# A change to a kernel

A Trainium2 kernel in raw Bass. Each change is traced through the code before it is run; then its result is given, and at the end why.

## The inputs

From the reference program:

~~~python
kernel_name = 'mk_gnn_preln_d4_gnn_r64_7e463f'
~~~

The reference program's inputs, by name, type and shape:

~~~text
x: float32 [100000, 64]
src: int32 [25000]
dst: int32 [25000]
edge_attr_16: float32 [25000, 16]
edge_attr_32: float32 [25000, 32]
edge_weight: float32 [25000]
L0_gnn_W_msg1: float32 [80, 16]
L0_gnn_b_msg1: float32 [16]
L0_gnn_W_skip1: float32 [64, 16]
L0_gnn_b_skip1: float32 [16]
L0_gnn_W_msg2: float32 [32, 16]
L0_gnn_b_msg2: float32 [16]
L0_gnn_W_skip2: float32 [16, 16]
L0_gnn_b_skip2: float32 [16]
L0_gnn_W_lin3: float32 [16, 64]
L0_gnn_b_lin3: float32 [64]
L1_gnn_W1: float32 [64, 160]
L1_gnn_b1: float32 [64]
L1_gnn_W2: float32 [64, 64]
L1_gnn_b2: float32 [64]
L1_gnn_w_ih: float32 [192, 64]
L1_gnn_w_hh: float32 [192, 64]
L1_gnn_b_ih: float32 [192]
L1_gnn_b_hh: float32 [192]
L2_gnn_W: float32 [11, 64, 64]
L2_gnn_bias: float32 [64]
L3_gnn_t: float32 [1]
~~~

## The kernel

This version passes the check below. Parts that the changes do not touch are left out, as marked.

~~~python
from contextlib import ExitStack, nullcontext
from math import comb, factorial
import concourse.bass as bass
from concourse import mybir
F32 = mybir.dt.float32
I32 = mybir.dt.int32
U32 = mybir.dt.uint32
ALU = mybir.AluOpType
ACT = mybir.ActivationFunctionType
AX = mybir.AxisListType
P = 128
N, D, E = 100000, 64, 25000
TILES = -(-E // P)
EP = TILES * P
PAD = (1 << 17) - 1
DIGITS = [(0, 6), (6, 6), (12, 5)]
GROUP = 7
GROUPS = TILES // GROUP
NO_ROW = 1 << 20
assert N < PAD and GROUPS * GROUP == TILES and GROUPS % 2 == 0
BANK = 512
NP, NC = 125, 16
CHUNKS = N // (NP * NC)
assert CHUNKS % 2 == 0 and CHUNKS * NP * NC == N
class Stage:
# ... lines 26 to 29 left out
    def sb(self, name, shape, dt=F32):
        return self.ctx.enter_context(self.nc.sbuf_tensor(f"{self.name}_{name}", shape, dt))
# ... lines 32 to 36 left out
    def sem(self, name):
        self.sems.append(self.nc.alloc_semaphore(f"{self.name}_{name}"))
        return self.sems[-1]
# ... lines 40 to 46 left out
        eng.wait_ge(sem, value)
        if not isinstance(value, int):
            eng.sem_inc(self.passed, 1)
class Chain:
    def __init__(self, stage, eng, sem):
        self.stage, self.eng, self.sem, self.n, self.base = stage, eng, sem, 0, 0
    def link(self, ins):
        self.n += 1
        ins.then_inc(self.sem, 1)
        self.stage.gate(self.eng, self.sem, self.base + self.n)
def halves(eng, count, body):
    body(0, True, False)
    with eng.Fori(1, count - 1) as i:
        body(i, False, False)
    body(count - 1, False, True)
def identity(st, eng, tile, sem):
    eng.memset(tile[:, :], 0.0).then_inc(sem, 1)
    eng.wait_ge(sem, 1)
    eng.affine_select(out=tile[:, :], in_=tile[:, :], compare_op=ALU.not_equal, fill=1.0, base=0,
                      pattern=[[-1, P]], channel_multiplier=1).then_inc(sem, 1)
def zero_pieces(*tables):
    pieces = []
    for z in tables:
        flat = z.rearrange("n w -> (n w)")
        size, at = flat.shape[0], 0
        while at < size:
            part = min(size - at, P * 4096)
            lanes = P if part % P == 0 else 125
            assert part % lanes == 0
            pieces.append((flat[at:at + part].rearrange("(p n) -> p n", p=lanes), lanes, part // lanes))
            at += part
    return pieces
def scatter_rows(nc, index, rows, width, table, bound):
    def attach(st):
        slot_i = [st.sb(f"move_i{h}", [P, GROUP], U32) for h in (0, 1)]
        slot_r = [st.sb(f"move_r{h}", [P, GROUP, width]) for h in (0, 1)]
        filled, sent = st.sem("move_filled"), [st.sem(f"move_sent{h}") for h in (0, 1)]
        def run(pool):
            def body(i, first, last):
                for h in (0, 1):
                    if not first:
                        st.gate(pool, sent[h], i * (16 * GROUP))
                    g = (2 * i + h) * GROUP
                    pool.tensor_copy(slot_i[h][:, :], index[:, bass.ds(g, GROUP)])
                    pool.tensor_copy(slot_r[h][:, :, :], rows[:, bass.ds(g, GROUP), :]).then_inc(filled, 1)
                    st.gate(pool, filled, 2 * i + h + 1)
                    for j in range(GROUP):
                        pool.indirect_dma_start(
                            table, bass.IndirectOffsetOnAxis(ap=slot_i[h][:, j:j + 1], axis=0),
                            slot_r[h][:, j, :], None, bounds_check=bound, oob_is_err=False).then_inc(sent[h], 16)
            halves(pool, GROUPS // 2, body)
            for h in (0, 1):
# ... lines 99 to 104 stand in the diff
        slot_r = [st.sb(f"move_r{h}", [P, GROUP, width]) for h in (0, 1)]
        filled, got = st.sem("move_filled"), [st.sem(f"move_got{h}") for h in (0, 1)]
        half = GROUPS // 2
        def run(pool):
            def take(i, h):
                st.gate(pool, got[h], (i + 1) * (16 * GROUP))
                pool.tensor_copy(found[:, bass.ds((2 * i + h) * GROUP, GROUP), :], slot_r[h][:, :, :])
            def body(i, first, last):
                for h in (0, 1):
                    if not first:
                        take(i - 1, h)
                    pool.tensor_copy(slot_i[h][:, :], index[:, bass.ds((2 * i + h) * GROUP, GROUP)]).then_inc(filled, 1)
                    st.gate(pool, filled, 2 * i + h + 1)
                    for j in range(GROUP):
                        pool.indirect_dma_start(slot_r[h][:, j, :], None, table,
                                                bass.IndirectOffsetOnAxis(ap=slot_i[h][:, j:j + 1], axis=0)).then_inc(got[h], 16)
            halves(pool, half, body)
            for h in (0, 1):
                take(half - 1, h)
        return run
    return attach
class NextEdge:
    def __init__(self, st, nc):
        self.nc = nc
        self.up, self.wrap = st.sb("shift_up", [P, P]), st.sb("shift_wrap", [P, P])
        self.moved, self.wrapped = st.ps("next_moved", [P, TILES]), st.ps("next_wrapped", [P, TILES])
        self.const, self.done = st.sem("shift_consts"), st.sem("next_done")
    def pool(self, pool):
        for tile in (self.up, self.wrap):
            pool.memset(tile[:, :], 0.0).then_inc(self.const, 1)
        pool.wait_ge(self.const, 2)
        for tile, base in ((self.up, -1), (self.wrap, P - 1)):
            pool.affine_select(out=tile[:, :], in_=tile[:, :], compare_op=ALU.not_equal, fill=1.0, base=base,
                               pattern=[[-1, P]], channel_multiplier=1).then_inc(self.const, 1)
    def tensor(self, pe, value):
        pe.wait_ge(self.const, 4)
        self.nc.tensor.matmul(self.moved[:, :], self.up[:, :], value, start=True, stop=True)
        self.nc.tensor.matmul(self.wrapped[:, :], self.wrap[:, :], value, start=True, stop=True).then_inc(self.done, 1)
    def vector(self, ch, out):
        ch.eng.wait_ge(self.done, 1)
        ch.link(self.nc.vector.tensor_copy(out[:, :], self.moved[:, :]))
        ch.link(self.nc.vector.tensor_tensor(out[:, 0:TILES - 1], out[:, 0:TILES - 1], self.wrapped[:, 1:], ALU.add))
SRC, DST, WGT, EA16, EA32, REC = 0, 1, 2, 3, 19, 52
NARROW = 4
class Sort:
    def __init__(self, nc, name, width, key, ping, pong, inputs):
        self.nc, self.name, self.width, self.key, self.inputs = nc, name, width, key, inputs
        self.ctx = ExitStack()
        self.rec = self.ctx.enter_context(nc.sbuf_tensor(f"{name}_records", [P, TILES, width], F32))
# ... lines 154 to 159 stand in the diff
        shift, bits = DIGITS[n]
        bins_n = 1 << bits
        st = Stage(nc, f"{self.name}_ranks{n}")
        onehot = st.sb("onehot", [P, bins_n, TILES])
        count = st.sb("count", [P, bins_n, TILES])
        bins = st.sb("bins", [P, bins_n])
        digit_i = st.sb("digit_i", [P, TILES], I32)
        digit, rank = st.sb("digit", [P, TILES]), st.sb("rank", [P, TILES])
        inbin, base, upto = (st.sb(x, [P, bins_n]) for x in ("inbin", "base", "upto"))
        below, ones = st.sb("below", [P, P]), st.sb("ones", [P, P])
        zero = st.sb("zero", [P, 4096])
        sums = st.ps("sums", [P, 2 * bins_n])
        loaded, blank, consts, step, counted, summed, zeroed, cleared = (
            st.sem(x) for x in ("loaded", "blank", "consts", "step", "counted", "summed", "zeroed", "cleared"))
        rec_key = rec[:, :, key].bitcast(I32)
        full, rest = E // TILES, E % TILES
        wide = self.width == REC
        if n == 0:
            src, dst, weight, ea16, ea32 = self.inputs
            column = st.sb("column", [P, 3, TILES])
        block = st.block()
        @block.sync
        def _(sync):
# ... lines 183 to 189 stand in the diff
                sync.dma_start(to[full:full + 1, 0:rest], a[full * TILES:E].rearrange("(p t) -> p t", p=1)).then_inc(loaded, 16)
            if wide:
                for a, to in ((ea16, rec[:, :, EA16:EA16 + 16]), (ea32, rec[:, :, EA32:EA32 + 32])):
                    sync.dma_start(to[0:full, :, :], a[0:full * TILES, :].rearrange("(p t) w -> p t w", p=full)).then_inc(loaded, 16)
                    sync.dma_start(to[full:full + 1, 0:rest, :], a[full * TILES:E, :].rearrange("(p t) w -> p t w", p=1)).then_inc(loaded, 16)
        n_loads = 1 if n else 10 if wide else 6
        @block.scalar
# ... lines 197 to 209 stand in the diff
                      allow_small_or_imprecise_dtypes=True).then_inc(consts, 1)
            pool.memset(ones[:, :], 1.0).then_inc(consts, 1)
            pool.memset(below[:, :], 1.0).then_inc(consts, 1)
            pool.wait_ge(consts, 3)
            pool.affine_select(out=below[:, :], in_=below[:, :], compare_op=ALU.is_gt, fill=0.0, base=0,
                               pattern=[[1, P]], channel_multiplier=-1).then_inc(consts, 1)
            if zeroes:
                pool.memset(zero[:, :], 0.0).then_inc(zeroed, 1)
        @block.tensor
        def _(pe):
            pe.wait_ge(consts, 4)
            pe.wait_ge(counted, 1)
            nc.tensor.matmul(sums[:, 0:bins_n], below[:, :], inbin[:, :], start=True, stop=True)
            nc.tensor.matmul(sums[:, bins_n:], ones[:, :], inbin[:, :], start=True, stop=True).then_inc(summed, 1)
        @block.vector
        def _(dve):
            link = Chain(st, dve, step).link
            dve.wait_ge(consts, 4)
# ... lines 228 to 234 stand in the diff
                                         ALU.logical_shift_right, ALU.bitwise_and))
            link(nc.vector.tensor_copy(digit[:, :], digit_i[:, :]))
            link(nc.vector.tensor_tensor(onehot[:, :, :], digit[:, None, :].to_broadcast([P, bins_n, TILES]),
                                         bins[:, :, None].to_broadcast([P, bins_n, TILES]), ALU.is_equal))
            flat1 = onehot[:, :, :].rearrange("p b t -> p (b t)")
            flat2 = count[:, :, :].rearrange("p b t -> p (b t)")
            link(nc.vector.tensor_tensor_scan(flat2, flat1, flat1, 0.0, ALU.add, ALU.max))
            link(nc.vector.tensor_copy(upto[:, :], count[:, :, TILES - 1]))
            nc.vector.tensor_copy(inbin[:, 0:1], upto[:, 0:1])
            nc.vector.tensor_tensor(inbin[:, 1:], upto[:, 1:], upto[:, 0:bins_n - 1], ALU.subtract).then_inc(counted, 1)
            dve.wait_ge(summed, 1)
            link(nc.vector.tensor_tensor_scan(base[:, :], sums[:, bins_n:], bins[:, :], 0.0, ALU.add, ALU.bypass))
            link(nc.vector.tensor_tensor(base[:, :], base[:, :], sums[:, bins_n:], ALU.subtract))
            link(nc.vector.tensor_tensor(base[:, :], base[:, :], sums[:, 0:bins_n], ALU.add))
            link(nc.vector.tensor_tensor(base[:, 1:], base[:, 1:], upto[:, 0:bins_n - 1], ALU.subtract))
            link(nc.vector.tensor_tensor(count[:, :, :], count[:, :, :],
                                         base[:, :, None].to_broadcast([P, bins_n, TILES]), ALU.add))
            link(nc.vector.tensor_tensor(count[:, :, :], count[:, :, :], onehot[:, :, :], ALU.mult))
            link(nc.vector.tensor_reduce(rank[:, :], count[:, :, :].rearrange("p b t -> p t b"), AX.X, ALU.add))
            link(nc.vector.tensor_scalar(rank_i[:, :], rank[:, :], -1.0, None, ALU.add))
        st.close()
    def close(self):
        self.ctx.close()
def broadcast(vector, partitions):
    return vector.rearrange("(a n) -> a n", a=1).to_broadcast([partitions, vector.shape[0]])
def by_chunk(table):
    return table[0:N, :].rearrange("(p c j) w -> p c j w", p=NP, c=CHUNKS)
class Norm:
    def __init__(self, st, nc):
        self.st, self.nc = st, nc
        self.total = [st.sb(f"ln_total{h}", [NP, NC]) for h in (0, 1)]
        self.var = [st.sb(f"ln_var{h}", [NP, NC]) for h in (0, 1)]
        self.centred = [st.sb(f"ln_centred{h}", [NP, NC, D]) for h in (0, 1)]
        self.square = [st.sb(f"ln_square{h}", [NP, NC, D]) for h in (0, 1)]
        self.eps = st.sb("ln_eps", [NP, 1])
        self.is_centred, self.is_squared, self.is_var, self.is_std = (
            st.sem(f"ln_{x}") for x in ("centred", "squared", "var", "std"))
    def centre(self, ch, h, x):
        nc = self.nc
        ch.link(nc.vector.tensor_reduce(self.total[h][:, :], x, AX.X, ALU.add))
        ch.link(nc.vector.tensor_scalar(self.total[h][:, :], self.total[h][:, :], -1.0 / D, None, ALU.mult))
        return nc.vector.tensor_tensor(self.centred[h][:, :, :], x, per_node(self.total[h]), ALU.add).then_inc(self.is_centred, 1)
    def square_up(self, act, i, h):
        self.st.gate(act, self.is_centred, 2 * i + h + 1)
        self.nc.scalar.activation(self.square[h][:, :, :], self.centred[h][:, :, :], ACT.Square).then_inc(self.is_squared, 1)
    def variance(self, ch, i, h):
        self.st.gate(ch.eng, self.is_squared, 2 * i + h + 1)
        self.nc.vector.tensor_reduce(self.var[h][:, :], self.square[h][:, :, :], AX.X, ALU.add).then_inc(self.is_var, 1)
    def root(self, act, i, h):
        self.st.gate(act, self.is_var, 2 * i + h + 1)
        self.nc.scalar.activation(self.var[h][:, :], self.var[h][:, :], ACT.Sqrt, bias=self.eps[:, :],
                                  scale=1.0 / D).then_inc(self.is_std, 1)
# ... lines 287 to 326 left out
def node_stage(nc, name, part, beside, ins, outs, units, at_once, cols, weights, biases, setup):
    first_chunk, chunks = part
    st = Stage(nc, f"{name}_{first_chunk}")
    steps = units // at_once
    parts = [(k, n, table, w) for k, (tables, w) in ins.items() for n, table in enumerate(tables)]
# ... lines 332 to 341 left out
    loaded = [st.sem(f"loaded{h}") for h in (0, 1)]
    stored = {k: [st.sem(f"stored_{k}{h}") for h in (0, 1)] for k in outs}
    ready, moved, copied, done, used = (
        st.sem(x) for x in ("source_ready", "transposed", "copied", "multiplied", "product_used"))
    def arrived(eng, i, h):
        st.gate(eng, loaded[h], (i + 1) * (16 * len(parts)))
# ... lines 348 to 373 left out
    def _(sync):
# ... lines 375 to 381 left out
        def load(i, h):
# ... lines 383 to 387 left out
            for k, n, table, w in parts:
                sync.dma_start(tin[k][h][:, :, n * w:(n + 1) * w], by_chunk(table)[:, bass.ds(chunk + first_chunk, 1), :, :]
                               .rearrange("p c j w -> p (c j) w")).then_inc(loaded[h], 16)
        slots(sync, chunks, [(0, load)])
    @block.scalar
    def _(act):
# ... lines 394 to 406 left out
        def store(k):
            def f(i, h):
                st.gate(act, hook["written"][k][0], 2 * i + h + 1)
                act.dma_start(by_chunk(outs[k][0])[:, bass.ds(2 * i + h + first_chunk, 1), :, :].rearrange("p c j w -> p (c j) w"),
# ... lines 411 to 459 left out
def projection_stage(nc, name, part, beside, ins, p_table, q_table, w_msg, w_skip, b_skip, per_unit, normed):
    width = P // per_unit
    def setup(st, tin, tout, bias, arrived, writable, product, used, ready):
        hid = [st.sb(f"hidden{h}", [NP, NC, width]) for h in (0, 1)]
# ... lines 464 to 497 left out
    weights = [(k * width, k * 32 + c, a) for k in range(per_unit) for c, a in ((0, w_msg), (16, w_skip))]
# ... lines 499 to 504 left out
        before = [st.sb(f"before{h}", [NP, NC, D]) for h in (0, 1)]
# ... lines 506 to 532 left out
def order_stage(nc, name, table, key, other, meta, degree=None):
    st = Stage(nc, name)
# ... lines 535 to 541 left out
    loaded, zeroed, keyed, step, made, written = (
        st.sem(n) for n in ("loaded", "zeroed", "keyed", "step", "made", "written"))
    if degree is not None:
        words_a, key_a = st.sb("words_a", [P, TILES, NARROW]), st.sb("key_a", [P, TILES])
        after, deg, start, before = st.sb("after", [P, TILES]), st.sb("deg", [P, TILES]), st.sb("start", [P, 1]), st.sb("before", [1, P + 1])
# ... lines 547 to 551 left out
    rows = table[0:EP, :].rearrange("(t p) w -> p t w", p=P)
# ... lines 553 to 565 left out
    def _(sync):
        with nc.allow_non_contiguous_dma("a few words of each record"):
            sync.dma_start(words[:, :, :], rows[:, :, 0:NARROW]).then_inc(loaded, 16)
            if degree is not None:
                sync.dma_start(words_a[:, :, :], table[0:EP, 0:NARROW].rearrange("(p t) w -> p t w", p=P)).then_inc(loaded, 16)
# ... lines 571 to 590 left out
    def _(dve):
        ch = Chain(st, dve, step)
        dve.wait_ge(loaded, 16 if degree is None else 32)
# ... lines 594 to 629 left out
def by_group(table, g, lo, hi, group=GROUP):
    return table[bass.ds(g * (group * P), group * P), lo:hi].rearrange("(j p) w -> p j w", p=P)
def edge_features_stage(nc, by_dst, w_e1, w_e2, b1, b2, eaw1, eaw2, ea32t):
    st = Stage(nc, "edge_features")
# ... lines 634 to 645 left out
        st.sem(n) for n in ("zeroed", "const", "loaded_w", "packed", "turned", "copied", "multiplied", "added"))
    loaded, stored16, stored32 = ([st.sem(f"{n}{h}") for h in (0, 1)] for n in ("loaded", "stored16_", "stored32_"))
# ... lines 648 to 656 left out
    def _(sync):
# ... lines 658 to 663 left out
        def load(i, h):
            unless_first(sync, i, turned, 2 * i + h - 1)
            sync.dma_start(attr[h][:, :, :], by_group(by_dst, 2 * i + h, EA16, EA16 + 48)).then_inc(loaded[h], 16)
        slots(sync, GROUPS, [(0, load)])
    @block.tensor
    def _(pe):
# ... lines 670 to 684 left out
        slots(pe, GROUPS, [(0, turn), (1, multiply)])
    @block.scalar
    def _(act):
        def copy(i, h):
# ... lines 689 to 695 left out
            act.dma_start(ea32t[:, bass.ds(g * (GROUP * P), GROUP * P)], t32[h][:, :]).then_inc(stored32[h], 16)
# ... lines 697 to 701 left out
        slots(act, GROUPS, [(0, copy), (2, store)])
        for h in (0, 1):
            act.wait_ge(stored32[h], 16 * (GROUPS // 2))
            act.wait_ge(stored16[h], 32 * (GROUPS // 2))
    @block.vector
    def _(dve):
        dve.wait_ge(loaded_w, 16 * (2 * GROUP + 2))
        def pack(i, h):
            st.gate(dve, loaded[h], (i + 1) * 16)
# ... lines 711 to 720 left out
        slots(dve, GROUPS, [(0, pack), (2, add_bias)])
    st.close()
def edge_stage(nc, name, meta, gathers, gathered, width, setup, scatter=None, add=False):
    st = Stage(nc, name)
# ... lines 725 to 727 left out
    index = [st.sb(f"index{h}", [P, len(gathers), GROUP], U32) for h in (0, 1)]
    to = [st.sb(f"to{h}", [P, GROUP], U32) for h in (0, 1)]
    keyslot = [st.sb(f"keyslot{h}", [P, GROUP]) for h in (0, 1)]
    rows = [st.sb(f"rows{h}", [P, GROUP, gathered]) for h in (0, 1)]
    values = [st.sb(f"values{h}", [P, GROUP, width]) for h in (0, 1)]
    same = [st.sb(f"same{h}", [P, GROUP, P]) for h in (0, 1)]
    carry = [st.sb(f"carry{h}", [P, GROUP, P]) for h in (0, 1)]
    sums = [st.sb(f"sums{h}", [P, GROUP, width]) for h in (0, 1)]
# ... lines 736 to 738 left out
        st.sem(n) for n in ("const", "loaded_meta", "index_ready", "to_ready", "key_turned", "same_made",
                            "values_ready", "summed", "sum_copied", "posted", "cleared"))
    got = [st.sem(f"gathered{h}") for h in (0, 1)]
    put = [st.sem(f"scattered{h}") for h in (0, 1)]
    half = GROUPS // 2
    per = 16 * GROUP
    hook = setup(st, dict(m=m, rows=rows, values=values, sums=sums, got=got, values_ready=values_ready,
# ... lines 746 to 758 left out
    def _(pool):
# ... lines 760 to 763 left out
        def gather(i, h, first):
# ... lines 765 to 768 left out
            for n, (table, _, at, wd) in enumerate(gathers):
                for j in range(GROUP):
                    pool.indirect_dma_start(rows[h][:, j, at:at + wd], None, table,
                                            bass.IndirectOffsetOnAxis(ap=index[h][:, n, j:j + 1], axis=0)).then_inc(got[h], 16)
        def send(i, h):
# ... lines 774 to 779 left out
            for j in range(GROUP):
                at = bass.IndirectOffsetOnAxis(ap=to[h][:, j:j + 1], axis=0)
                if add:
                    pool.indirect_dma_start(scatter, at, hook["sent"][h][:, j, :], None, compute_op=ALU.add).then_inc(put[h], 16)
                else:
                    pool.indirect_dma_start(scatter, at, sums[h][:, j, :], None, bounds_check=N - 1,
                                            oob_is_err=False).then_inc(put[h], 16)
# ... lines 787 to 799 left out
    def _(pe):
# ... lines 801 to 812 left out
        def sum_up(i, h, first):
            g = 2 * i + h
            st.gate(pe, values_ready, g + 1)
            for j in range(GROUP):
# ... lines 817 to 820 left out
                nc.tensor.matmul(psum[b][:, 0:width], same[h][:, j, :], values[h][:, j, :], start=True, stop=False)
# ... lines 822 to 824 left out
                nc.tensor.matmul(psum[b][:, 0:width], carry[h][:, j, :], before, start=False, stop=True).then_inc(summed, 1)
# ... lines 826 to 844 left out
    def _(act):
        if "act_start" in hook:
            hook["act_start"](act)
        def body(i, first, last):
            for h in (0, 1):
# ... lines 850 to 863 left out
                for j in range(GROUP):
                    st.gate(act, summed, g * GROUP + j + 1)
                    nc.scalar.activation(sums[h][:, j, :], psum[(h * GROUP + j) % 2][:, 0:width], ACT.Copy).then_inc(copied, 1)
# ... lines 867 to 870 left out
    def _(dve):
# ... lines 872 to 874 left out
        def stage(i, h, first):
# ... lines 876 to 879 left out
            for n, (_, row, _, _) in enumerate(gathers):
                nc.vector.tensor_copy(index[h][:, n, :], mi[:, row, bass.ds(g * GROUP, GROUP)])
            nc.vector.tensor_copy(keyslot[h][:, :], m[:, KEY, bass.ds(g * GROUP, GROUP)]).then_inc(idx_ready, 1)
        def stage_to(i, h, first):
            if not first:
                st.gate(dve, put[h], i * per)
            nc.vector.tensor_copy(to[h][:, :], mi[:, LAST, bass.ds((2 * i + h) * GROUP, GROUP)]).then_inc(to_ready, 1)
        def compare(i, h, first):
# ... lines 888 to 892 left out
            for row, mat in ((KEY, same), (PREV, carry)):
                ins = nc.vector.tensor_tensor(mat[h][:, :, :], turned,
                                              m[:, row, bass.ds(g * GROUP, GROUP)].unsqueeze(2).to_broadcast([P, GROUP, P]),
# ... lines 896 to 920 left out
def conv_edges(nc, name, meta, p_table, eaw, agg):
    def setup(st, c):
# ... lines 923 to 928 left out
        def values(dve, i, h, first):
            st.gate(dve, c["got"][h], (i + 1) * c["per"])
            st.gate(dve, arrived[h], (i + 1) * 16)
            return nc.vector.tensor_tensor(c["values"][h][:, :, :], c["rows"][h][:, :, :], feat[h][:, :, :], ALU.add)
        return {"sync": sync, "values": values}
    edge_stage(nc, name, meta, [(p_table, OTHER, 0, 16)], 16, 16, setup, scatter=agg)
def message_edges(nc, meta, h_table, ea32t, w1t, b1, w2t, b2, agg):
    def setup(st, c):
# ... lines 937 to 953 left out
        def sync(eng, i, h, first):
            if not first:
                st.gate(eng, hidden, 2 * i - 1 + h)
            eng.dma_start(attr[h][:, :], ea32t[:, bass.ds((2 * i + h) * (GROUP * P), GROUP * P)]).then_inc(arrived[h], 16)
        def pe(eng, i, h, first):
# ... lines 959 to 962 left out
            for j in range(GROUP):
                ins = nc.tensor.transpose(pt[:, j * P:(j + 1) * P], c["rows"][h][:, j, :], c["ident"][:, :])
# ... lines 965 to 997 left out
def gru_stage(nc, part, beside, x1, h1, agg, w_iht, w_hht, b_ih, b_hh, x2, h2):
    def setup(st, tin, tout, bias, arrived, writable, product, used, ready):
# ... lines 1000 to 1002 left out
        rest = [st.sb(f"rest{h}", [NP, NC, D]) for h in (0, 1)]
# ... lines 1004 to 1012 left out
        def vector(ch):
# ... lines 1014 to 1029 left out
            def mix(i, h):
# ... lines 1031 to 1034 left out
                ch.link(nc.vector.tensor_tensor(new[h][:, :, :], new[h][:, :, :], rest[h][:, :, :], ALU.mult))
# ... lines 1036 to 1043 left out
        def scalar(act, copies):
            def open_gates(i, h):
# ... lines 1046 to 1048 left out
                nc.scalar.activation(rest[h][:, :, :], gates[h][:, :, D:2 * D], ACT.Sigmoid, scale=-1.0).then_inc(flipped, 1)
# ... lines 1050 to 1061 left out
def cheb_weights_stage(nc, w, taylor):
    st = Stage(nc, "cheb_weights")
    terms = w.shape[0]
    wk, v = st.sb("w", [D, terms, D]), st.sb("v", [D, terms, D])
    loaded, step, stored = st.sem("loaded"), st.sem("step"), st.sem("stored")
    block = st.block()
    @block.sync
    def _(sync):
        sync.dma_start(wk[:, :, :], w.rearrange("k i o -> i k o")).then_inc(loaded, 16)
# ... lines 1071 to 1074 left out
    def _(dve):
        ch = Chain(st, dve, step)
        dve.wait_ge(loaded, 16)
# ... lines 1078 to 1086 left out
def cheb_stage(nc, x2, h2, agg, info, w0, bias_, h3, out):
    def setup(st, tin, tout, bias, arrived, writable, product, used, ready):
# ... lines 1089 to 1097 left out
        def pool(ch):
            def prepare(i, h):
# ... lines 1100 to 1103 left out
                rates = rate[:, bass.ds((2 * i + h) * NC, NC)].unsqueeze(2).to_broadcast([NP, NC, D])
# ... lines 1105 to 1151 left out
LIST = 8
BODY = 2 * GROUP * P
BODIES = EP // BODY
FEW = 2
FINE = 2 * FEW * P
FINES = EP // FINE
NEST = 7
assert FINES % NEST == 0 and FINES * FINE == EP
ZERO_ROW = EP
# ... lines 1161 to 1170 left out
def link_stage(nc, name, source, info, bodies_in, meta, next_list, bodies_out):
    st = Stage(nc, name)
# ... lines 1173 to 1175 left out
        st.sb(n, [P, TILES]) for n in ("next", "dst", "same", "low", "last", "pos", "flag", "tmp", "rank"))
# ... lines 1177 to 1179 left out
    rec = st.sb("records", [P, TILES, LIST])
    blank = st.sb("blank", [P, TILES, LIST])
# ... lines 1182 to 1191 left out
    loaded, const, step, cleared, flagged, ranked, rooted, made, stored, keyed = (
        st.sem(n) for n in ("loaded", "const", "step", "cleared", "flagged", "ranked",
                            "rooted", "made", "stored", "keyed"))
    block = st.block()
    n_loads = 2
    given_rec = st.sb("given_records", [P, TILES, LIST])
    following = NextEdge(st, nc)
    def load(sync):
        rows = source[0:EP, :].rearrange("(t p) w -> p t w", p=P)
        sync.dma_start(given_rec[:, :, :], rows).then_inc(loaded, 16)
        sync.dma_start(given[:, :], bodies_in).then_inc(loaded, 16)
    def fill_and_store(sync):
        sync.dma_start(info.rearrange("(p n) w -> p n w", p=NP), blank_info[:, :, :]).then_inc(cleared, 16)
        if next_list is not None:
            sync.dma_start(next_list.rearrange("(t p) w -> p t w", p=P), blank[:, :, :]).then_inc(cleared, 16)
# ... lines 1207 to 1219 left out
    def _(pool):
# ... lines 1221 to 1224 left out
        pool.memset(blank[:, :, :], 0.0).then_inc(const, 1)
# ... lines 1226 to 1237 left out
        pool.memset(blank[:, :, 0:2], float(PAD)).then_inc(rooted, 1)
        pool.memset(blank[:, :, 4:5], float(ZERO_ROW)).then_inc(rooted, 1)
# ... lines 1240 to 1242 left out
        pool.wait_ge(loaded, 16 * n_loads)
        bodies = pool.value_load(given[0:1, 0:1], min_val=1, max_val=BODIES)
        pool.wait_ge(cleared, 16 if next_list is None else 32)
        for n in range(passes):
            def move(i):
                c = i + bodies * n
                for h in (0, 1):
                    st.gate(pool, staged[h], c + 1)
                    for j in range(GROUP):
                        at = bass.IndirectOffsetOnAxis(ap=slot_i[h][:, j:j + 1], axis=0)
                        if n == 0:
                            pool.indirect_dma_start(info, at, slot_2[h][:, j, :], None, bounds_check=N - 1,
                                                    oob_is_err=False).then_inc(moves[h], 16)
                        elif n == 1:
                            pool.indirect_dma_start(slot_2[h][:, j, :], None, info, at).then_inc(moves[h], 16)
                        else:
                            pool.indirect_dma_start(next_list, at, slot_r[h][:, j, :], None, bounds_check=EP - 1,
                                                    oob_is_err=False).then_inc(moves[h], 16)
# ... lines 1261 to 1274 left out
    def _(dve):
        ch = Chain(st, dve, step)
        link, v = ch.link, nc.vector
        dve.wait_ge(loaded, 16 * n_loads)
# ... lines 1279 to 1281 left out
        for to, w in ((dst[:, :], 1), (m[:, WEIGHT, :], 2), (m[:, WEIGHT2, :], 3), (pointer[:, :], 4)):
# ... lines 1283 to 1304 left out
        def send(index, rows, slots, n):
            def body(i):
                c = i + bodies * n
                for h in (0, 1):
# ... lines 1309 to 1314 left out
                    ins = v.tensor_copy(slot_i[h][:, :], index[:, bass.ds(g, GROUP)])
                    if rows is not None:
                        ins = v.tensor_copy(slots[h][:, :, :], rows[:, bass.ds(g, GROUP), :])
                    ins.then_inc(staged[h], 1)
                if rows is None:
                    for h in (0, 1):
                        st.gate(dve, moves[h], (c + 1) * (16 * GROUP))
                        ins = v.tensor_copy(found[:, bass.ds((2 * i + h) * GROUP, GROUP), :], slot_2[h][:, :, :])
# ... lines 1323 to 1335 left out
        if next_list is not None:
            link(v.tensor_copy(rec[:, :, 3], m[:, WEIGHT2, :]))
# ... lines 1338 to 1340 left out
        link(v.memset(rec[:, :, 5:LIST], 0.0))
        for w, a in ((0, m[:, KEY, :]), (1, dst[:, :]), (2, m[:, WEIGHT, :]), (4, found[:, :, 0])):
            link(v.tensor_copy(rec[:, :, w], a))
# ... lines 1344 to 1356 left out
        send(at_rank, rec, slot_r, 2)
    st.close()
class FirstLink:
    def __init__(self, nc, source, degree, info, meta, next_list, bodies_out):
# ... lines 1361 to 1364 left out
        self.m, self.rec, self.low = sb("meta", [P, META, TILES]), sb("records", [P, TILES, LIST]), sb("low", [P, TILES])
# ... lines 1366 to 1371 left out
    def list_up(self):
        return scatter_rows(self.nc, self.at_rank, self.rec, LIST, self.next_list, EP - 1)
    def begin(self):
        nc, m, low = self.nc, self.m, self.low
        st = Stage(nc, "link1_begin")
        mi = m[:, :, :].bitcast(U32)
        tmp, last, pos, npos, deg = (st.sb(n, [P, TILES]) for n in ("tmp", "last", "pos", "npos", "deg"))
        blank, blank_info = st.sb("blank", [P, TILES, LIST]), st.sb("blank_info", [NP, N // NP, 2])
        loaded, const, filled, step, cleared = (st.sem(n) for n in ("loaded", "const", "filled", "step", "cleared"))
        block = st.block()
        @block.sync
        def _(sync):
            sync.dma_start(m[:, :, :], self.source).then_inc(loaded, 16)
            with nc.allow_non_contiguous_dma("one word of each record"):
                sync.dma_start(deg[:, :], self.degree.rearrange("(t p) -> p t", p=P)).then_inc(loaded, 16)
            sync.wait_ge(filled, 3)
            sync.dma_start(self.info.rearrange("(p n) w -> p n w", p=NP), blank_info[:, :, :]).then_inc(cleared, 16)
            sync.dma_start(self.next_list.rearrange("(t p) w -> p t w", p=P), blank[:, :, :]).then_inc(cleared, 16)
            sync.wait_ge(cleared, 32)
        @block.gpsimd
        def _(pool):
            pool.iota(pos[:, :], pattern=[[P, TILES]], base=0, channel_multiplier=1,
                      allow_small_or_imprecise_dtypes=True).then_inc(const, 1)
            pool.memset(blank[:, :, :], 0.0).then_inc(const, 1)
            pool.memset(blank_info[:, :, :], 0.0).then_inc(const, 1)
            pool.wait_ge(const, 3)
            pool.memset(blank[:, :, 0:2], float(PAD)).then_inc(filled, 1)
            pool.memset(blank[:, :, 4:5], float(ZERO_ROW)).then_inc(filled, 1)
            pool.memset(blank_info[:, :, 0:1], float(ZERO_ROW)).then_inc(filled, 1)
        @block.vector
        def _(dve):
            link, v = Chain(st, dve, step).link, nc.vector
            dve.wait_ge(loaded, 32)
# ... lines 1405 to 1421 left out
    def middle(self):
        nc, m, found, rec = self.nc, self.m, self.found, self.rec
        st = Stage(nc, "link1_middle")
# ... lines 1425 to 1461 left out
        def _(dve):
# ... lines 1463 to 1472 left out
            link(v.tensor_tensor(rec[:, :, 3], m[:, WEIGHT2, :], m[:, WEIGHT2, :], ALU.mult))
            link(v.memset(rec[:, :, 5:LIST], 0.0))
            for w, a in ((0, m[:, KEY, :]), (1, self.at_dst[:, :]), (2, m[:, WEIGHT, :]), (4, found[:, :, 0])):
                link(v.tensor_copy(rec[:, :, w], a))
# ... lines 1477 to 1491 left out
def first_cheb_edges(nc, meta, h_table, taylor, sums_table, target):
    def setup(st, c):
        w1 = st.sb("taylor1", [D, D])
        turned = st.sb("sums_t", [D, GROUP * P])
        sent = [st.sb(f"sent{h}", [P, GROUP, D]) for h in (0, 1)]
# ... lines 1497 to 1524 left out
        def values(eng, i, h, first):
            st.gate(eng, c["got"][h], (i + 1) * c["per"])
            w = c["m"][:, WEIGHT2, bass.ds((2 * i + h) * GROUP, GROUP)].unsqueeze(2).to_broadcast([P, GROUP, D])
            return nc.vector.tensor_tensor(c["values"][h][:, :, :], c["rows"][h][:, :, :], w, ALU.mult)
        def post(eng, i, h, first):
# ... lines 1530 to 1532 left out
            return nc.vector.tensor_copy(sent[h][:, :, :], pr[h][:, 0:GROUP * D].rearrange("p (j w) -> p j w", w=D))
# ... lines 1534 to 1536 left out
        return {"sync_start": lambda eng: eng.dma_start(w1[:, :], taylor[D:2 * D, :]).then_inc(loaded_w, 16),
# ... lines 1538 to 1540 left out
                "values": values, "post": post, "sent": sent}
# ... lines 1542 to 1546 left out
def first_expm_edges(nc, meta, h_table, t, factors, terms_table, target):
    def setup(st, c):
        K1 = factors.shape[1]
        sent = [st.sb(f"sent{h}", [P, GROUP, D]) for h in (0, 1)]
# ... lines 1551 to 1559 left out
        def sync(eng, i, h, first):
            st.gate(eng, c["posted"], 2 * i + h + 1)
            eng.dma_start(by_group(terms_table, 2 * i + h, 0, D), sent[h][:, :, :]).then_inc(stored[h], 16)
        def values(eng, i, h, first):
            st.gate(eng, c["got"][h], (i + 1) * c["per"])
            w = c["m"][:, WEIGHT, bass.ds((2 * i + h) * GROUP, GROUP)].unsqueeze(2).to_broadcast([P, GROUP, D])
            return nc.vector.tensor_tensor(c["values"][h][:, :, :], c["rows"][h][:, :, :], w, ALU.mult)
        def post(eng, i, h, first):
# ... lines 1568 to 1571 left out
            return nc.vector.tensor_scalar(sent[h][:, :, :], c["sums"][h][:, :, :], coef[:, 1:2], None, ALU.mult)
# ... lines 1573 to 1575 left out
        return {"sync_start": sync_start, "vector_start": vector_start, "sync": sync, "sync_end": sync_end,
                "values": values, "post": post, "sent": sent}
    edge_stage(nc, "expm_first", meta, [(h_table, OTHER, 0, D)], D, D, setup, scatter=target, add=True)
def tier_stage(nc, name, meta, bodies_in, before, tables, level, pairs, target, group=GROUP, taylor=None, expm=None):
    st = Stage(nc, name)
# ... lines 1581 to 1585 left out
    index, keyslot, rows, values = two("index", [P, group], U32), two("keyslot", [P, group]), two("rows", [P, group, D]), two("values", [P, group, D])
# ... lines 1587 to 1592 left out
    (const, loaded, staged, key_turned, same_made, values_ready, summed, copied, stored, step, cleared, scaled,
     turned_s, tcopied, product, checked, tested, level_ready, placed, cstep) = (st.sem(n) for n in (
         "const", "loaded", "staged", "key_turned", "same_made", "values_ready", "summed", "sum_copied",
         "stored", "step", "cleared", "scaled", "sums_turned", "turned_copied", "product", "checked", "tested",
         "level_ready", "placed", "coef_step"))
    got, sent, put = ([st.sem(f"{n}{h}") for h in (0, 1)] for n in ("gathered", "sent", "put"))
    if taylor is not None:
# ... lines 1600 to 1603 left out
        n_loads = 3
    else:
# ... lines 1606 to 1609 left out
        n_loads = 5
# ... lines 1611 to 1614 left out
    def levels(eng, run):
        run(0, level, before, tables[0], OTHER)
# ... lines 1617 to 1621 left out
        with eng.Fori(0, 2 * pairs // at_once) as q:
            st.gate(eng, level_ready, at_once * q + 1)
            any_due = eng.value_load(flag[0:1, 0:1], min_val=0, max_val=1)
            with eng.If(any_due > 0):
                for k in range(at_once):
# ... lines 1627 to 1630 left out
                    with eng.If(due > 0) if k else nullcontext():
                        run(n, n + level, tables[k % 2], tables[1 - k % 2], OWN)
# ... lines 1633 to 1638 left out
    def count(eng):
        eng.wait_ge(loaded, 16 * n_loads)
# ... lines 1641 to 1646 left out
    def _(sync):
        sync.dma_start(m[:, :, 0:TILES], meta).then_inc(loaded, 16)
        sync.dma_start(given[:, :], bodies_in).then_inc(loaded, 16)
        if taylor is not None:
            sync.dma_start(v[:, :, :], taylor.rearrange("(k i) o -> i k o", i=D)).then_inc(loaded, 16)
        else:
            for n in (0, 1):
                sync.dma_start(fac[:, n * K1:(n + 1) * K1], broadcast(factors[n, :], P)).then_inc(loaded, 16)
            sync.dma_start(tt[:, :], broadcast(t, P)).then_inc(loaded, 16)
        bodies, over_list = count(sync)
        def run(n, k, source, into, row):
            def body(i):
                c = n * bodies + i
                for h in (0, 1):
                    if taylor is not None:
                        st.gate(sync, copied, c * (2 * group) + (h + 1) * group)
                    else:
                        st.gate(sync, scaled, c * 2 + (h + 1))
                    sync.dma_start(by_group(into, 2 * i + h, 0, D, group), kept[h][:, :, :]).then_inc(stored, 16)
            over_list(body)
        levels(sync, run)
        st.gate(sync, stored, bodies * 32)
    @block.gpsimd
    def _(pool):
# ... lines 1671 to 1675 left out
        def run(n, k, source, into, row):
            def body(i):
                c = n * bodies + i
                st.gate(pool, staged, c + 1)
                for h in (0, 1):
                    for j in range(group):
                        pool.indirect_dma_start(rows[h][:, j, :], None, source,
                                                bass.IndirectOffsetOnAxis(ap=index[h][:, j:j + 1], axis=0)).then_inc(got[h], 16)
            over_list(body)
        levels(pool, run)
        def add(i):
            for h in (0, 1):
                st.gate(pool, sent[h], i + 1)
                for j in range(group):
                    pool.indirect_dma_start(target, bass.IndirectOffsetOnAxis(ap=index[h][:, j:j + 1], axis=0),
                                            rows[h][:, j, :], None, compute_op=ALU.add).then_inc(put[h], 16)
# ... lines 1692 to 1695 left out
    def _(pe):
# ... lines 1697 to 1699 left out
        def run(n, k, source, into, row):
            def body(i):
                c = n * bodies + i
                st.gate(pe, staged, c + 1)
                for h in (0, 1):
                    if h:
                        st.gate(pe, same_made, c * 2 + 1)
                    for j in range(group):
                        ins = nc.tensor.transpose(pkey[:, j * P:(j + 1) * P], keyslot[h][:, j:j + 1].to_broadcast([P, P]), ident[:, :])
                    ins.then_inc(key_turned, 1)
                for h in (0, 1):
                    st.gate(pe, values_ready, c * 2 + h + 1)
                    for j in range(group):
                        tile = h * group + j
                        if tile >= 2:
                            st.gate(pe, copied, c * (2 * group) + (tile - 1))
                        nc.tensor.matmul(psum[tile % 2][:, 0:D], same[h][:, j, :], values[h][:, j, :], start=True, stop=False)
                        if tile:
                            st.gate(pe, copied, c * (2 * group) + tile)
                        prior = sums[h][:, j - 1, :] if j else sums[1 - h][:, group - 1, :]
                        nc.tensor.matmul(psum[tile % 2][:, 0:D], carry[h][:, j, :], prior, start=False, stop=True).then_inc(summed, 1)
                if taylor is None:
                    return
                for h in (0, 1):
                    st.gate(pe, copied, c * (2 * group) + (h + 1) * group)
                    if h:
                        st.gate(pe, tcopied, c * 2 + 1)
                    for j in range(group):
                        ins = nc.tensor.transpose(pt[0:D, j * P:(j + 1) * P], sums[h][:, j, :], ident[:, :])
                    ins.then_inc(turned_s, 1)
                    st.gate(pe, tcopied, c * 2 + h + 1)
                    if h:
                        st.gate(pe, placed, c * 2 + 1)
                    for j in range(group):
                        ins = nc.tensor.matmul(pr[:, j * D:(j + 1) * D], turned[:, j * P:(j + 1) * P],
                                               v[:, bass.ds(k, 1), :].rearrange("i k o -> i (k o)"), start=True, stop=True)
                    ins.then_inc(product, 1)
            over_list(body)
            st.gate(pe, checked, n + 1)
            nc.tensor.matmul(pr[:, 0:1], ones[:, :], some[:, :], start=True, stop=True).then_inc(tested, 1)
        levels(pe, run)
    @block.scalar
    def _(act):
        act.wait_ge(cleared, 3)
        bodies, over_list = count(act)
        def run(n, k, source, into, row):
            def body(i):
                c = n * bodies + i
                for h in (0, 1):
                    for j in range(group):
                        st.gate(act, summed, c * (2 * group) + (h * group + j + 1))
                        nc.scalar.activation(sums[h][:, j, :], psum[(h * group + j) % 2][:, 0:D], ACT.Copy).then_inc(copied, 1)
                if taylor is None:
                    return
                for h in (0, 1):
                    st.gate(act, turned_s, c * 2 + h + 1)
                    if h:
                        st.gate(act, product, c * 2 + 1)
                    nc.scalar.activation(turned[:, :], pt[0:D, 0:group * P], ACT.Copy).then_inc(tcopied, 1)
            over_list(body)
        levels(act, run)
    @block.vector
    def _(dve):
# ... lines 1763 to 1769 left out
        def run(n, k, source, into, row):
# ... lines 1771 to 1773 left out
            def stage(i):
                for h in (0, 1):
                    g = (2 * i + h) * group
                    vx.tensor_copy(index[h][:, :], mi[:, row, bass.ds(g, group)])
                    ins = vx.tensor_copy(keyslot[h][:, :], m[:, KEY, bass.ds(g, group)])
                ins.then_inc(staged, 1)
            def body(i):
                c = n * bodies + i
                for h in (0, 1):
                    st.gate(dve, key_turned, c * 2 + h + 1)
                    turned_k = pkey[:, 0:group * P].rearrange("p (j e) -> p j e", e=P)
                    for r, mat in ((KEY, same), (PREV, carry)):
                        ins = vx.tensor_tensor(mat[h][:, :, :], turned_k,
                                               m[:, r, bass.ds((2 * i + h) * group, group)].unsqueeze(2).to_broadcast([P, group, P]), ALU.is_equal)
                    ins.then_inc(same_made, 1)
                for h in (0, 1):
                    st.gate(dve, got[h], (c + 1) * per)
                    w = m[:, weight, bass.ds((2 * i + h) * group, group)].unsqueeze(2).to_broadcast([P, group, D])
                    vx.tensor_tensor(values[h][:, :, :], rows[h][:, :, :], w, ALU.mult).then_inc(values_ready, 1)
# ... lines 1793 to 1795 left out
                for h in (0, 1):
                    part = acc[:, bass.ds((2 * i + h) * group, group), :]
# ... lines 1798 to 1804 left out
                    else:
                        st.gate(dve, copied, c * (2 * group) + (h + 1) * group)
                        vx.tensor_scalar(kept[h][:, :, :], sums[h][:, :, :], coef[:, bass.ds(k, 1)], None, ALU.mult).then_inc(scaled, 1)
# ... lines 1808 to 1810 left out
                        else:
                            vx.scalar_tensor_tensor(out=part, in0=kept[h][:, :, :], scalar=fac[:, bass.ds(k + K1, 1)], in1=part,
# ... lines 1813 to 1829 left out
        levels(dve, run)
        def give(i):
            for h in (0, 1):
# ... lines 1833 to 1835 left out
                vx.tensor_copy(index[h][:, :], mi[:, LAST, bass.ds(g, group)])
                vx.tensor_copy(rows[h][:, :, :], acc[:, bass.ds(g, group), :]).then_inc(sent[h], 1)
        over_list(give)
    st.close()
def gnn(nc, x, src, dst, ea16, ea32, ew, w, factors, out):
# ... lines 1841 to 1843 left out
    by_dst, half_d = dram("by_dst", [EP, REC]), dram("half_d", [EP, REC])
    by_src, half_s = dram("by_src", [EP, NARROW]), dram("half_s", [EP, NARROW])
    p1, q1, p2, q2, agg1, agg2 = (dram(n, [N, 16]) for n in ("p1", "q1", "p2", "q2", "agg1", "agg2"))
    eaw1, eaw2, ea32t = dram("eaw1", [EP, 16]), dram("eaw2", [EP, 16]), dram("ea32t", [32, EP])
# ... lines 1848 to 1850 left out
    aggc = dram("aggc", [N + EP, D])
    degree, info1 = dram("degree", [EP]), dram("info1", [N, 2])
    infos = [info1] + [dram(f"info{n}", [N, 2]) for n in (2, 3, 4)]
    metas = [dram(f"meta{n}", [P, META, TILES]) for n in (1, 2, 3, 4)]
    lists = [None] + [dram(f"list{n}", [EP, LIST]) for n in (2, 3, 4)]
    counts = [None] + [nc.dram_tensor(f"bodies{n}", [1, 2], I32, kind="Internal").ap() for n in (2, 3, 4)]
    level_sums = [dram(f"sums{n}", [EP + P, D]) for n in (1, 2, 3)]
    turns = [dram(f"turn{n}", [EP + P, D]) for n in (0, 1)]
    zeroes = zero_pieces(agg1, agg2, agg3, aggc, out[N:, :], level_sums[0][EP:, :], *level_sums[1:], *turns)
    share = -(-len(zeroes) // (2 * len(DIGITS)))
    inputs = (src, dst, ew, ea16, ea32)
    sort = Sort(nc, "sort_dst", REC, DST, by_dst, half_d, inputs)
# ... lines 1863 to 1907 left out
def kernel(**inputs):
# ... lines 1909 to 1911 left out
    from concourse.bass_utils import run_bass_kernel_spmd as run
# ... lines 1913 to 1929 left out
    out = nc.dram_tensor("out_nodes", (N + EP, D), mb.dt.float32, kind="ExternalOutput").ap()
    gnn(nc, *[aps[n] for n in INS], {n: aps[n] for n in WS}, fac, out)
    r = run(nc, [arrays], core_ids=[0])
    return r.results[0]["out_nodes"][0:N]
~~~

## The check

Each version is built for the chip and then run in the instruction-level simulator with its race detector on. The run must end, and the outputs must be finite and agree with the reference within bounds. A version can fail by a data race, a semaphore race, a deadlock, NaN or inf, wrong values, a read of memory that it has not written, or a refusal by the build. The simulator fills memory that was never written with NaN and refuses most reads of bytes that still belong to an earlier tile.

## Change 1, to the kernel above

~~~diff
--- before.py
+++ after.py
@@ -99,6 +99,20 @@
                 pool.wait_ge(sent[h], 16 * GROUP * (GROUPS // 2))
         return run
     return attach
+def scatter_wide_rows(nc, index, rows, table, bound):
+    def attach(st):
+        sent = [st.sem(f"move_sent{h}") for h in (0, 1)]
+        def run(pool):
+            for t in range(TILES):
+                i, h = t // (2 * GROUP), t // GROUP % 2
+                if i and t % GROUP == 0:
+                    pool.wait_ge(sent[h], i * (16 * GROUP))
+                pool.indirect_dma_start(table, bass.IndirectOffsetOnAxis(ap=index[:, t:t + 1], axis=0),
+                                        rows[:, t, :], None, bounds_check=bound, oob_is_err=False).then_inc(sent[h], 16)
+            for h in (0, 1):
+                pool.wait_ge(sent[h], 16 * GROUP * (GROUPS // 2))
+        return run
+    return attach
 def gather_rows(nc, index, found, width, table):
     def attach(st):
         slot_i = [st.sb(f"move_i{h}", [P, GROUP], U32) for h in (0, 1)]
@@ -154,6 +168,8 @@
         self.rank_i = self.ctx.enter_context(nc.sbuf_tensor(f"{name}_rank", [P, TILES], U32))
         self.tables = [ping if (len(DIGITS) - 1 - n) % 2 == 0 else pong for n in range(len(DIGITS))]
     def scatter(self, n):
+        if self.width == REC:
+            return scatter_wide_rows(self.nc, self.rank_i, self.rec, self.tables[n][:, :], EP - 1)
         return scatter_rows(self.nc, self.rank_i, self.rec, self.width, self.tables[n][:, :], EP - 1)
     def ranks(self, n, zeroes):
         nc, rec, rank_i, key = self.nc, self.rec, self.rank_i, self.key
@@ -183,7 +199,7 @@
             if n:
                 sync.dma_start(rec[:, :, :], self.tables[n - 1][0:EP, :].rearrange("(p t) w -> p t w", p=P)).then_inc(loaded, 16)
                 return
-            sync.wait_ge(blank, 3)
+            sync.wait_ge(blank, 4)
             for a, to in ((src.bitcast(F32), column[:, 0, :]), (dst.bitcast(F32), column[:, 1, :]),
                           (weight, column[:, 2, :])):
                 sync.dma_start(to[0:full, :], a[0:full * TILES].rearrange("(p t) -> p t", p=full)).then_inc(loaded, 16)
@@ -197,13 +213,18 @@
         def _(act):
             if zeroes:
                 act.wait_ge(zeroed, 1)
+                act.wait_ge(loaded, 16 * n_loads)
                 for to, lanes, words in zeroes:
                     act.dma_start(to, zero[0:lanes, 0:words]).then_inc(cleared, 16)
                 act.wait_ge(cleared, 16 * len(zeroes))
         @block.gpsimd
         def _(pool):
             if n == 0:
-                pool.memset(rec[:, :, :], 0.0).then_inc(blank, 1)
+                if wide:
+                    pool.memset(rec[:, rest:, :], 0.0).then_inc(blank, 1)
+                    pool.memset(rec[:, 0:rest, EA32 + 32:], 0.0).then_inc(blank, 1)
+                else:
+                    pool.memset(rec[:, :, :], 0.0).then_inc(blank, 2)
                 pool.memset(column[:, 0:2, rest:].bitcast(I32), PAD).then_inc(blank, 1)
                 pool.memset(column[:, 2, rest:], 0.0).then_inc(blank, 1)
             pool.iota(bins[:, :], pattern=[[1, bins_n]], base=0, channel_multiplier=0,
@@ -228,7 +249,7 @@
             dve.wait_ge(loaded, 16 * n_loads)
             if n == 0:
                 if not wide:
-                    dve.wait_ge(blank, 3)
+                    dve.wait_ge(blank, 4)
                 for at, c in ((SRC, 0), (DST, 1), (WGT, 2)):
                     link(nc.vector.tensor_copy(rec[:, :, at], column[:, c, :]))
             link(nc.vector.tensor_scalar(digit_i[:, :], rec_key, shift, (1 << bits) - 1,
~~~

### Trace

1. Hunks in order.
   - New `scatter_wide_rows`: two semaphores `move_sent0/1`, 196 unrolled indirect DMAs that read `index[:, t:t+1]` and `rows[:, t, :]` in place, with no slot tiles.
   - `Sort.scatter` picks it when `self.width == REC`.
   - In `ranks`, the sync queue waits for `blank` 4 instead of 3.
   - The scalar queue gets `act.wait_ge(loaded, 16 * n_loads)` ahead of the zero-fill DMAs.
   - The pool queue blanks the wide `rec` by two partial memsets. The narrow `rec` keeps one memset, now with `then_inc(blank, 2)`.
   - The vector queue's narrow wait becomes 4.

2. Constants. TILES = ceil(25000/128) = 196 and EP = 25088. GROUPS = 28 and GROUPS // 2 = 14. `full` = 25000 // 196 = 127 and `rest` = 25000 − 24892 = 108. EA32 + 32 = 51 and REC = 52.

3. Scatter loop, first trips. For t = 0..6, i = 0 and h = 0, so there is no wait and seven DMAs add 112 to `sent[0]`. For t = 7..13, h = 1 and `sent[1]` gets 112. At t = 14, i = 1 and h = 0, and the wait is for `sent[0]` ≥ 112. Only seven DMAs have been issued on that semaphore, so the value is reached only when all of them are complete. At t = 21 the same holds for `sent[1]`. Could a later DMA's partial count fill in for an earlier one, the hazard the Trainium skill's DMA page describes for two DMAs sharing a semaphore? Each wait asks for the whole sum issued so far on its semaphore, so no partial count meets it.

4. Middle and last trips. At t = 98, i = 7 and h = 0, and the wait is for 784; 7·7 = 49 DMAs of that half have been issued, and 49·16 = 784. At t = 182, i = 13 and the wait is for 1456 = 91·16. At t = 189, i = 13 and h = 1, with the same 1456. The end waits for `16 * GROUP * (GROUPS // 2)` = 1568 on each half, and 98·16 = 1568. Both are reached exactly, so neither a hang nor an early exit arises.

5. Operands of the new DMA. `rank_i` is U32 `[P, TILES]`, and a one-column slice of it has the form of `slot_i[h][:, j:j + 1]`. `rows[:, t, :]` is 52 contiguous fp32 words per partition with partitions in dim 0. The offset is a multiple of 208 bytes, so it is element aligned. The index maximum is t = 195, inside TILES. The queue is gpsimd, which the DMA page requires for indirect transfers. These are legal.

6. Can anything overwrite `rec` or `rank_i` while the DMAs read them in place? The slot copies used to decouple the source; now both must hold still until completion. `run` ends only after both waits for 1568, so no read outlives it. The writers are the `ranks` stages: sync loads `rec` for digit n+1 from `self.tables[n - 1]`, which depends on the finished scatter, and DVE writes `rank_i` at the end of `ranks`. The old body read `rec` up to its last group as well, so a concurrent writer would already need exclusion over nearly the same span. The calls at lines 1863 to 1907 are left out, so which stage stands beside the scatter is not seen. The waits for 1568 at the end of `run`, followed by the close of the stage that runs it, keep the same sort's next load behind it.

7. Who writes those bytes first? `rank_i` comes from the last `link(nc.vector.tensor_scalar(rank_i...` in `ranks`, which gates DVE on completion before `st.close()`. Destination rows are distinct ranks, and the number in flight stays at two groups, 14 DMAs at most. Nothing new about DRAM overlap or ring load appears.

8. Blanking coverage of the wide `rec` at n = 0, by region.
   - Columns 0 to 2, all partitions and t: DVE copies them from `column`. `column` is loaded for partitions 0..126 at all t and for partition 127 at t < 108, and memset for t ≥ 108 beforehand.
   - Columns 3 to 18 and 19 to 50: the ea16 and ea32 DMAs cover partitions 0..126 in full and partition 127 for t 0..107. The rest, partition 127 at t 108..195, is covered by `rec[:, rest:, :]`.
   - Column 51: t ≥ 108 by the first memset, t < 108 by `rec[:, 0:rest, EA32 + 32:]`, shape [128, 108, 1].
   
   So every word the scatter reads is written. Leaving out column 51 below `rest` would have left words that the scatter reads unwritten; the second memset prevents that.

9. Order of those writes. The two `rec` memsets are disjoint, so the GPSIMD page's warning about Q7 cores of consecutive Pool instructions has no shared bytes to act on. The loads overlap the first memset on partitions 0..126 at t ≥ 108. They start after `sync.wait_ge(blank, 4)`, and the wide increments are 1+1+1+1 = 4, the whole total, so all four must be done. DVE writes columns 0..2 after `loaded` 160, which follows the DMAs, which follow blank 4. That is ordered transitively.

10. Narrow case: 2+1+1 = 4. Could sync pass with one memset missing? The other sums are 2, 3 or 3, all below 4. DVE also waits for 4. The open question is the increment of 2 on a compute instruction. The Trainium skill's overview lists compute semaphores as incrementing by 1. It states that as a convention beside the DMA rule and shows no build message for another amount, so a small build risk remains.

11. Scalar queue. `n_loads` is bound before the block and is 1, 10 or 6. Increments for n = 0 are 3·2 = 6, plus 2·2 = 4 if wide, giving 96 or 160. For n > 0 a single DMA gives 16. Does a cycle form? ACT waits for sync's loads; sync waits only for `blank`; pool waits only for its own `consts`. No printed line of sync, pool or DVE waits for `cleared`. The ring does not close. The `zero` tile is still guarded by `zeroed` ≥ 1, and the final wait on `cleared` is unchanged.

12. Space and semaphores. The wide scatter drops two slot pairs and one semaphore and adds no tile, so no pressure appears. It uses plain `wait_ge` with integers, and `gate` touches `passed` only for non-integer values, so that bookkeeping is consistent.

13. Weighing. No counted value is missed and no byte is left unwritten. The riskiest new access is the DMA reading `rec` and `rank_i` directly, closed by `pool.wait_ge(sent[h], 16 * GROUP * (GROUPS // 2))`. What remains is the increment by 2 and the unseen neighbours of the scatter. The forecast is a pass.

Verdict before the run: it passes the check (chance of passing: 87 in 100).

### Result

The version passed the check.

## Why change 1 passed

A near version failed with a semaphore race:

~~~text
SemaphoreRace: Pool (I-218) waits for semaphore $121 project1_0_move_sent >= 16, which can be met by Pool (I-176) (incremented it to 16) and also by Pool (I-215) (incremented it to 224): on hardware the wait may pass after either.
~~~

From that version to this one:

~~~diff
--- before.py
+++ after.py
@@ -102,12 +102,14 @@
 def scatter_wide_rows(nc, index, rows, table, bound):
     def attach(st):
-        sent = st.sem("move_sent")
+        sent = [st.sem(f"move_sent{h}") for h in (0, 1)]
         def run(pool):
             for t in range(TILES):
-                if t >= 2 * GROUP:
-                    pool.wait_ge(sent, 16 * (t - 2 * GROUP + 1))
+                i, h = t // (2 * GROUP), t // GROUP % 2
+                if i and t % GROUP == 0:
+                    pool.wait_ge(sent[h], i * (16 * GROUP))
                 pool.indirect_dma_start(table, bass.IndirectOffsetOnAxis(ap=index[:, t:t + 1], axis=0),
-                                        rows[:, t, :], None, bounds_check=bound, oob_is_err=False).then_inc(sent, 16)
-            pool.wait_ge(sent, 16 * TILES)
+                                        rows[:, t, :], None, bounds_check=bound, oob_is_err=False).then_inc(sent[h], 16)
+            for h in (0, 1):
+                pool.wait_ge(sent[h], 16 * GROUP * (GROUPS // 2))
         return run
     return attach
~~~

The easiest place to break was the throttle in `scatter_wide_rows`, a wait on DMAs while later ones are in flight.

The near version used one semaphore. At t = 14 it had issued 14 DMAs, up to 14·16 = 224, and waited for 16·(14 − 14 + 1) = 16. The message names exactly that: a wait for `project1_0_move_sent >= 16`, which the increment to 16 or the one to 224 can meet. The message supplies the fault: the wait can be met by an increment that it did not count and that is ordered neither after the wait nor after the increments that it counted. The DMA page gives the reason: DMAs in flight on one semaphore can fill each other's counts.

The passing version splits `sent` by group parity and keeps `if i and t % GROUP == 0: pool.wait_ge(sent[h], i * (16 * GROUP))`. At t = 14, `sent[0]` has had seven DMAs and the wait asks for 112, their whole sum. At t = 189, `sent[1]` has had 91 and the wait asks for 1456. Each wait therefore needs every increment issued so far on its semaphore. The final waits for 1568 = 98·16 on each half keep `run` open until every in-place read of `rec` and `rank_i` is complete.

The near version's final `16 * TILES` also covered all its DMAs, so its early waits endanger pacing rather than the source bytes; its effect on a chip is not run.

The trace in hindsight. The forecast was right. Steps 3 and 4 decided it: they compare each wait with the whole sum issued on its own semaphore, which is the property that the near version lacked. Recounted, 112, 784, 1456 and 1568 hold, and so do the `blank` totals of 4 and the loads of 96 or 160. One detail of step 6 is false: `ranks(n)` loads from `self.tables[n - 1]`, so the load for digit n+1 reads `self.tables[n]`, the table that the scatter of digit n has just written; the dependence that the step names stands. The pass settles the doubt of step 10 for the build and the simulator: `then_inc(blank, 2)` on a memset is accepted. It does not settle it for the chip. Step 6 rested partly on the left-out calls that place the scatter beside other stages; the pass shows no race there in the simulator.

To carry over. When a scatter loop throttles itself on DMA semaphores, check at each wait that the value equals the full sum issued so far on that semaphore, or that every increment beyond it is ordered after the ones counted; a smaller value with more DMAs in flight and no such order can be met by different increments.
